# A change to a kernel

A Trainium2 kernel in Tile. Each change is traced through the code before it is run; then its result is given, and at the end why.

## The kernel

This version passes the check below.

~~~python
from contextlib import ExitStack
import concourse.bass as bass
import concourse.tile as tile
from concourse import mybir
from concourse.bass import ds, ts
from concourse.masks import make_identity
from concourse._compat import with_exitstack
F32 = mybir.dt.float32
AF = mybir.ActivationFunctionType
ALU = mybir.AluOpType
PSUM = bass.MemoryType.PSUM
P = 128
TB = 512
OFF = 4
EPS = 1e-5
PP0 = -1e38
@with_exitstack
def tile_rwkv_attn_hadamard_ffn(
    ctx: ExitStack,
    tc: tile.TileContext,
    x: bass.AP,
    vecs: bass.AP,
    wrT: bass.AP,
    wkT: bass.AP,
    wvT: bass.AP,
    woT: bass.AP,
    w1T: bass.AP,
    w2T: bass.AP,
    w3T: bass.AP,
    had: bass.AP,
    out: bass.AP,
    n_batch: int,
):
    nc = tc.nc
    NT, C = x.shape
    F = w1T.shape[1]
    NB = C // P
    NF = F // P
    NTT = TB // P
    n_chunks = NT // TB
    per_batch = n_chunks // n_batch
    const = ctx.enter_context(tc.tile_pool(name="const", bufs=1))
    xpool = ctx.enter_context(tc.tile_pool(name="xpool", bufs=2 * NTT))
    mixp = ctx.enter_context(tc.tile_pool(name="mixp", bufs=6))
    rkvp = ctx.enter_context(tc.tile_pool(name="rkvp", bufs=NB))
    one = ctx.enter_context(tc.tile_pool(name="one", bufs=1))
    hp = ctx.enter_context(tc.tile_pool(name="hp", bufs=2))
    small = ctx.enter_context(tc.tile_pool(name="small", bufs=3))
    ps = ctx.enter_context(tc.tile_pool(name="ps", bufs=4, space=PSUM))
    ps_acc = ctx.enter_context(tc.tile_pool(name="ps_acc", bufs=NTT, space=PSUM))
    def load_x(i):
        tiles = []
        for t in range(NTT):
            xt = xpool.tile([P, C], F32, tag="x", name=f"x_{i}_{t}")
            nc.sync.dma_start(out=xt, in_=x[ds(i * TB + t * P, P), :])
            tiles.append(xt)
        return tiles
    x_next = load_x(0)
    vec = const.tile([P, 5, NB], F32, name="vec")
    nc.sync.dma_start(out=vec, in_=vecs.rearrange("p (v c) -> p v c", v=5))
    def load_square(w, name):
        t = const.tile([P, NB, C], F32, name=name)
        nc.sync.dma_start(out=t, in_=w.rearrange("(b p) h -> p b h", p=P))
        return t
    wr, wk, wv = load_square(wrT, "wr"), load_square(wkT, "wk"), load_square(wvT, "wv")
    had_sb = const.tile([P, P], F32, name="had_sb")
    nc.sync.dma_start(out=had_sb, in_=had)
    w2 = []
    for j in range(NF):
        t = const.tile([P, C], F32, name=f"w2_{j}")
        nc.sync.dma_start(out=t, in_=w2T[ts(j, P), :])
        w2.append(t)
    w1, w3 = [], []
    NG = 4
    FG = F // NG
    for g in range(NG):
        for lst, w, nm in ((w1, w1T, "w1"), (w3, w3T, "w3")):
            t = const.tile([P, NB, FG], F32, name=f"{nm}_{g}")
            nc.sync.dma_start(out=t, in_=w[:, ts(g, FG)].rearrange("(b p) h -> p b h", p=P))
            lst.append(t)
    wo = load_square(woT, "wo")
    ident = const.tile([P, P], F32, name="ident")
    make_identity(nc, ident)
    neg_half = const.tile([P, 1], F32, name="neg_half")
    nc.gpsimd.memset(neg_half, -0.5)
    omm = const.tile([P, 3, NB], F32, name="omm")
    nc.vector.tensor_scalar(omm, vec[:, 0:3, :], -1.0, 1.0, ALU.mult, ALU.add)
    weff = const.tile([P, NB], F32, name="weff")
    nc.scalar.activation(weff, vec[:, 3, :], AF.Exp)
    nc.vector.tensor_scalar(weff, weff, -1.0, None, ALU.mult)
    carry = [const.tile([P, 3], F32, name=f"carry_{h}") for h in range(NB)]
    xnT = one.tile([P, NB, OFF + TB], F32, name="xnT")
    def layernorm(i, t, xt):
        stats = small.tile([P, nc.vector.BN_STATS_DIM], F32, tag="stats", name=f"st_{i}_{t}")
        mv = small.tile([P, nc.vector.BN_AGGR_DIM], F32, tag="mv", name=f"mv_{i}_{t}")
        rstd = small.tile([P, 1], F32, tag="rstd", name=f"rstd_{i}_{t}")
        nc.vector.bn_stats(out=stats, in_=xt)
        nc.vector.bn_aggr(out=mv, in_=stats)
        nc.vector.tensor_scalar(rstd, mv[:, 1:2], EPS, None, ALU.add)
        nc.gpsimd.tensor_tensor(rstd, rstd, neg_half, ALU.pow)
        xn = mixp.tile([P, C], F32, tag="mix", name=f"xn_{i}_{t}")
        nc.vector.tensor_scalar(xn, xt, mv[:, 0:1], rstd, ALU.subtract, ALU.mult)
        return xn
    def transposed(i, t, xn):
        pt = ps.tile([P, NB, P], F32, tag="mm", name=f"pt_{i}_{t}")
        for c in range(NB):
            nc.tensor.transpose(pt[:, c, :], xn[:, ts(c, P)], ident)
        nc.scalar.copy(xnT[:, :, ds(OFF + t * P, P)], pt)
    def token_before(i):
        if i % per_batch == 0:
            nc.vector.memset(xnT[:, :, OFF - 1 : OFF], 0.0)
        else:
            nc.vector.tensor_copy(xnT[:, :, OFF - 1 : OFF], xnT[:, :, OFF + TB - 1 : OFF + TB])
    def mixed(i, kind):
        tiles = []
        for c in range(NB):
            m = mixp.tile([P, TB], F32, tag="mix", name=f"mix_{i}_{kind}_{c}")
            nc.scalar.activation(m, xnT[:, c, OFF - 1 : OFF - 1 + TB], AF.Copy, scale=omm[:, kind, c : c + 1])
            nc.vector.scalar_tensor_tensor(
                m, xnT[:, c, OFF : OFF + TB], vec[:, kind, c : c + 1], m, ALU.mult, ALU.add
            )
            tiles.append(m)
        return tiles
    def projected(i, kind, mix):
        w, tag = ((wr, "r"), (wk, "k"), (wv, "v"))[kind]
        res = []
        for h in range(NB):
            pp = ps.tile([P, TB], F32, tag="mm", name=f"p{tag}_{i}_{h}")
            for c in range(NB):
                nc.tensor.matmul(pp, lhsT=w[:, c, ts(h, P)], rhs=mix[c], start=(c == 0), stop=(c == NB - 1))
            t = rkvp.tile([P, TB], F32, tag=tag, name=f"{tag}_{i}_{h}")
            if kind == 0:
                nc.scalar.activation(t, pp, AF.Sigmoid)
            else:
                nc.scalar.copy(t, pp)
            res.append(t)
        return res
    def wkv(i, h, r, k, v):
        w_h, u_h = weff[:, h : h + 1], vec[:, 4, h : h + 1]
        st = one.tile([P, 3, TB + 1], F32, tag="st", name=f"state_{i}_{h}")
        e = one.tile([P, 3, TB], F32, tag="e", name=f"e_{i}_{h}")
        pp, aa, bb = st[:, 0, :], st[:, 1, :], st[:, 2, :]
        pp0, pp1 = pp[:, 0:TB], pp[:, 1 : TB + 1]
        e1b, e2b, e1 = e[:, 0, :], e[:, 1, :], e[:, 2, :]
        tt, stt, scan = nc.vector.tensor_tensor, nc.vector.scalar_tensor_tensor, nc.vector.tensor_tensor_scan
        nc.vector.tensor_copy(st[:, :, 0:1], carry[h].unsqueeze(2))
        scan(pp1, w_h.to_broadcast([P, TB]), k, pp[:, 0:1], ALU.add, ALU.max)
        tt(e2b, k, pp1, ALU.subtract)
        stt(e1b, pp0, w_h, pp1, ALU.add, ALU.subtract)
        stt(e1, k, u_h, pp0, ALU.add, ALU.max)
        stt(k, k, u_h, e1, ALU.add, ALU.subtract)
        tt(e1, pp0, e1, ALU.subtract)
        nc.scalar.activation(e, e, AF.Exp)
        nc.scalar.activation(k, k, AF.Exp)
        yield
        tt(aa[:, 1 : TB + 1], e2b, v, ALU.mult)
        scan(aa[:, 1 : TB + 1], e1b, aa[:, 1 : TB + 1], aa[:, 0:1], ALU.mult, ALU.add)
        scan(bb[:, 1 : TB + 1], e1b, e2b, bb[:, 0:1], ALU.mult, ALU.add)
        nc.vector.tensor_copy(carry[h].unsqueeze(2), st[:, :, TB : TB + 1])
        tt(v, k, v, ALU.mult)
        yield
        num, den = e1b, e2b
        tt(den, e1, bb[:, 0:TB], ALU.mult)
        tt(den, den, k, ALU.add)
        nc.vector.reciprocal(den, den)
        tt(num, e1, aa[:, 0:TB], ALU.mult)
        tt(num, num, v, ALU.add)
        tt(r, r, num, ALU.mult)
        tt(r, r, den, ALU.mult)
        yield
    def up(i, j):
        g0, jj = j // (NF // NG), j % (NF // NG)
        pg = ps.tile([P, TB], F32, tag="mm", name=f"pg_{i}_{j}")
        pu = ps.tile([P, TB], F32, tag="mm", name=f"pu_{i}_{j}")
        for pt, w in ((pg, w1[g0]), (pu, w3[g0])):
            for c in range(NB):
                nc.tensor.matmul(
                    pt, lhsT=w[:, c, ts(jj, P)], rhs=xnT[:, c, OFF : OFF + TB], start=(c == 0), stop=(c == NB - 1)
                )
        hid = hp.tile([P, TB], F32, tag="hid", name=f"hid_{i}_{j}")
        nc.scalar.activation(hid, pg, AF.Sigmoid)
        nc.vector.tensor_tensor(hid, hid, pg, ALU.mult)
        nc.vector.tensor_tensor(hid, hid, pu, ALU.mult)
        return hid
    def down(j, hid, acc):
        for t in range(NTT):
            nc.tensor.matmul(acc[t], lhsT=hid[:, ts(t, P)], rhs=w2[j], start=(j == 0), stop=False)
    def fold_hadamard():
        cur = list(w2)
        spare = [mixp.tile([P, C], F32, tag="mix", name=f"fold_{s}") for s in range(2)]
        temps = list(spare)
        s = 1
        while s < NF:
            for a in range(NF):
                if a & s:
                    continue
                b = a | s
                d = spare.pop(0)
                nc.vector.tensor_tensor(d, cur[a], cur[b], ALU.subtract)
                nc.vector.tensor_tensor(cur[a], cur[a], cur[b], ALU.add)
                spare.append(cur[b])
                cur[b] = d
            s *= 2
        homes = [t for t in spare if not any(t is m for m in temps)]
        order = sorted(range(NF), key=lambda j: not any(cur[j] is m for m in temps))
        for j in order:
            home = homes.pop(0) if any(cur[j] is m for m in temps) else cur[j]
            pw = ps.tile([P, C], F32, tag="mm", name=f"pw_{j}")
            nc.tensor.matmul(pw, lhsT=had_sb, rhs=cur[j], start=True, stop=True)
            nc.scalar.mul(home, pw, 1.0 / float(F) ** 0.5)
            w2[j] = home
    token_before(0)
    for t in range(NTT):
        transposed(0, t, layernorm(0, t, x_next[t]))
    mix_r = mixed(0, 0)
    for i in range(n_chunks):
        x_cur = x_next
        if i % per_batch == 0:
            for h in range(NB):
                nc.vector.memset(carry[h][:, 0:1], PP0)
                nc.vector.memset(carry[h][:, 1:3], 0.0)
        r = projected(i, 0, mix_r)
        k = projected(i, 1, mixed(i, 1))
        v = projected(i, 2, mixed(i, 2))
        if i == 0:
            fold_hadamard()
        last = i + 1 == n_chunks
        if not last:
            x_next = load_x(i + 1)
        pieces = (None for h in range(NB) for _ in wkv(i, h, r[h], k[h], v[h]))
        acc = [ps_acc.tile([P, C], F32, tag="acc", name=f"acc_{i}_{t}") for t in range(NTT)]
        hid, xn = None, []
        for j in range(NF):
            new = up(i, j)
            next(pieces, None)
            if hid is not None:
                down(j - 1, hid, acc)
            hid = new
            if not last and j >= NF - NTT:
                xn.append(layernorm(i + 1, j - (NF - NTT), x_next[j - (NF - NTT)]))
        for _ in pieces:
            pass
        if not last:
            token_before(i + 1)
            for t in range(NTT):
                transposed(i + 1, t, xn[t])
            mix_r = mixed(i + 1, 0)
        down(NF - 1, hid, acc)
        for t in range(NTT):
            for h in range(NB):
                nc.tensor.matmul(acc[t], lhsT=r[h][:, ts(t, P)], rhs=wo[:, h, :], start=False, stop=(h == NB - 1))
            nc.vector.tensor_tensor(x_cur[t], acc[t], x_cur[t], ALU.add)
            nc.sync.dma_start(out=out[ds(i * TB + t * P, P), :], in_=x_cur[t])
def kernel(**inputs):
    import numpy as np
    import concourse.bacc as bacc
    from concourse.bass_utils import run_bass_kernel_spmd
    a = {n.split("_", 1)[1]: np.asarray(v) for n, v in inputs.items()}
    x = a["attn_x"]
    B, T, C = x.shape
    vecs = np.stack([a["attn_" + n] for n in ("mu_r", "mu_k", "mu_v", "wkv_w", "wkv_u")])
    vecs = vecs.reshape(5, C // P, P).transpose(2, 0, 1).reshape(P, 5 * (C // P))
    had = np.ones((1, 1), np.float32)
    while had.shape[0] < P:
        had = np.block([[had, had], [had, -had]])
    arrays = {
        "x": x.reshape(B * T, C),
        "vecs": vecs,
        "wrT": a["attn_Wr"].T,
        "wkT": a["attn_Wk"].T,
        "wvT": a["attn_Wv"].T,
        "woT": a["attn_Wo"].T,
        "w1T": a["ffn_W1"].T,
        "w2T": a["ffn_W2"].T,
        "w3T": a["ffn_W3"].T,
        "had": had,
    }
    arrays = {n: np.ascontiguousarray(v) for n, v in arrays.items()}
    nc = bacc.Bacc("TRN2", target_bir_lowering=False, num_devices=1)
    args = {
        n: nc.dram_tensor(n, v.shape, mybir.dt.from_np(v.dtype), kind="ExternalInput").ap() for n, v in arrays.items()
    }
    out = nc.dram_tensor("out", (B * T, C), F32, kind="ExternalOutput").ap()
    with tile.TileContext(nc) as tc:
        tile_rwkv_attn_hadamard_ffn(tc, **args, out=out, n_batch=B)
    r = run_bass_kernel_spmd(nc, [arrays], core_ids=[0])
    return r.results[0]["out"].reshape(B, T, C)
~~~

## The check

Each version is built for the chip and then run in the instruction-level simulator with its race detector on. The run must end, and the outputs must be finite and agree with the reference within bounds. A version can fail by a data race, a semaphore race, a deadlock, NaN or inf, wrong values, a read of memory that it has not written, or a refusal by the build. The simulator fills memory that was never written with NaN and refuses most reads of bytes that still belong to an earlier tile. Tile gives a tile its slot at its first write; tiles of one tag take their slots in the order in which the code first writes them, while other ready work may be reordered; a deadlock over slots is found when the kernel is built.

## Change 1, to the kernel above

~~~diff
--- before.py
+++ after.py
@@ -3,22 +3,33 @@
 import concourse.tile as tile
 from concourse import mybir
 from concourse.bass import ds, ts
-from concourse.masks import make_identity
 from concourse._compat import with_exitstack
 F32 = mybir.dt.float32
 AF = mybir.ActivationFunctionType
 ALU = mybir.AluOpType
 PSUM = bass.MemoryType.PSUM
+DRAM = bass.MemoryType.DRAM
 P = 128
-TB = 512
+H = 512
+TB = 2 * H
+TP = TB // P
 OFF = 4
 EPS = 1e-5
 PP0 = -1e38
+class InOrder:
+    def __init__(self, tc, engine):
+        self.tc, self.engine = tc, engine
+    def __getattr__(self, op):
+        issue = getattr(self.engine, op)
+        def ordered(*args, **kwargs):
+            return self.tc.keep_in_program_order(issue(*args, **kwargs))
+        return ordered
 @with_exitstack
 def tile_rwkv_attn_hadamard_ffn(
     ctx: ExitStack,
     tc: tile.TileContext,
     x: bass.AP,
+    xT: bass.AP,
     vecs: bass.AP,
     wrT: bass.AP,
     wkT: bass.AP,
@@ -28,229 +39,320 @@
     w2T: bass.AP,
     w3T: bass.AP,
     had: bass.AP,
-    out: bass.AP,
+    outT: bass.AP,
     n_batch: int,
 ):
     nc = tc.nc
     NT, C = x.shape
     F = w1T.shape[1]
     NB = C // P
+    KH = NB // 2
     NF = F // P
-    NTT = TB // P
-    n_chunks = NT // TB
-    per_batch = n_chunks // n_batch
+    ND = NF + NB
+    n_blocks = NT // TB
+    per_batch = n_blocks // n_batch
+    pe, dve, act, pool, sp = (InOrder(tc, e) for e in (nc.tensor, nc.vector, nc.scalar, nc.gpsimd, nc.sync))
     const = ctx.enter_context(tc.tile_pool(name="const", bufs=1))
-    xpool = ctx.enter_context(tc.tile_pool(name="xpool", bufs=2 * NTT))
-    mixp = ctx.enter_context(tc.tile_pool(name="mixp", bufs=6))
-    rkvp = ctx.enter_context(tc.tile_pool(name="rkvp", bufs=NB))
-    one = ctx.enter_context(tc.tile_pool(name="one", bufs=1))
-    hp = ctx.enter_context(tc.tile_pool(name="hp", bufs=2))
-    small = ctx.enter_context(tc.tile_pool(name="small", bufs=3))
-    ps = ctx.enter_context(tc.tile_pool(name="ps", bufs=4, space=PSUM))
-    ps_acc = ctx.enter_context(tc.tile_pool(name="ps_acc", bufs=NTT, space=PSUM))
-    def load_x(i):
-        tiles = []
-        for t in range(NTT):
-            xt = xpool.tile([P, C], F32, tag="x", name=f"x_{i}_{t}")
-            nc.sync.dma_start(out=xt, in_=x[ds(i * TB + t * P, P), :])
-            tiles.append(xt)
-        return tiles
-    x_next = load_x(0)
+    ring_a = ctx.enter_context(tc.tile_pool(name="ring_a", bufs=3))
+    ring_b = ctx.enter_context(tc.tile_pool(name="ring_b", bufs=2))
+    small = ctx.enter_context(tc.tile_pool(name="small", bufs=2))
+    ps = ctx.enter_context(tc.tile_pool(name="ps", bufs=1, space=PSUM))
+    dram = ctx.enter_context(tc.tile_pool(name="dram", bufs=1, space=DRAM))
+    up_w = dram.tile([NF, P, 7, KH, P], F32, name="up_w")
+    down_w = dram.tile([NB, P, NF, P], F32, name="down_w")
+    stat_d = dram.tile([n_blocks, 2, TB], F32, name="stat_d")
+    hid = const.tile([P, NF, TB], F32, name="hid")
+    xnT = const.tile([P, NB, OFF + TB], F32, name="xnT")
+    tf = const.tile([P, 4, KH, H], F32, name="tf")
+    r_sb, k_sb, v_sb = (const.tile([P, NB, TB], F32, name=n) for n in ("r_sb", "k_sb", "v_sb"))
+    sa, sb = (const.tile([P, OFF + TB], F32, name=n) for n in ("sa", "sb"))
+    e1b, e1 = (const.tile([P, TB], F32, name=n) for n in ("e1b", "e1"))
+    banks = [ps.tile([P, H], F32, name=f"bank{b}") for b in range(8)]
+    turn = [0]
+    def bank():
+        turn[0] += 1
+        return banks[(turn[0] - 1) % 8]
+    x_tok = k_sb.rearrange("p b t -> p (b t)").rearrange("p (t c) -> p t c", c=C)
+    spread = v_sb[:, 0:2, :]
+    stage = [v_sb[:, 2 + s // 2, ts(s % 2, H)] for s in range(4)]
+    mix_of = {1: tf.rearrange("p f k t -> p (f k t)").rearrange("p (b t) -> p b t", t=TB)}
+    mix_of[2], mix_of[0] = hid[:, NF // 2 : NF // 2 + NB, :], hid[:, NF // 2 + NB : NF, :]
     vec = const.tile([P, 5, NB], F32, name="vec")
-    nc.sync.dma_start(out=vec, in_=vecs.rearrange("p (v c) -> p v c", v=5))
-    def load_square(w, name):
-        t = const.tile([P, NB, C], F32, name=name)
-        nc.sync.dma_start(out=t, in_=w.rearrange("(b p) h -> p b h", p=P))
-        return t
-    wr, wk, wv = load_square(wrT, "wr"), load_square(wkT, "wk"), load_square(wvT, "wv")
+    omm = const.tile([P, 3, NB], F32, name="omm")
+    weff = const.tile([P, NB], F32, name="weff")
     had_sb = const.tile([P, P], F32, name="had_sb")
-    nc.sync.dma_start(out=had_sb, in_=had)
-    w2 = []
-    for j in range(NF):
-        t = const.tile([P, C], F32, name=f"w2_{j}")
-        nc.sync.dma_start(out=t, in_=w2T[ts(j, P), :])
-        w2.append(t)
-    w1, w3 = [], []
-    NG = 4
-    FG = F // NG
-    for g in range(NG):
-        for lst, w, nm in ((w1, w1T, "w1"), (w3, w3T, "w3")):
-            t = const.tile([P, NB, FG], F32, name=f"{nm}_{g}")
-            nc.sync.dma_start(out=t, in_=w[:, ts(g, FG)].rearrange("(b p) h -> p b h", p=P))
-            lst.append(t)
-    wo = load_square(woT, "wo")
-    ident = const.tile([P, P], F32, name="ident")
-    make_identity(nc, ident)
-    neg_half = const.tile([P, 1], F32, name="neg_half")
-    nc.gpsimd.memset(neg_half, -0.5)
-    omm = const.tile([P, 3, NB], F32, name="omm")
-    nc.vector.tensor_scalar(omm, vec[:, 0:3, :], -1.0, 1.0, ALU.mult, ALU.add)
-    weff = const.tile([P, NB], F32, name="weff")
-    nc.scalar.activation(weff, vec[:, 3, :], AF.Exp)
-    nc.vector.tensor_scalar(weff, weff, -1.0, None, ALU.mult)
-    carry = [const.tile([P, 3], F32, name=f"carry_{h}") for h in range(NB)]
-    xnT = one.tile([P, NB, OFF + TB], F32, name="xnT")
-    def layernorm(i, t, xt):
-        stats = small.tile([P, nc.vector.BN_STATS_DIM], F32, tag="stats", name=f"st_{i}_{t}")
-        mv = small.tile([P, nc.vector.BN_AGGR_DIM], F32, tag="mv", name=f"mv_{i}_{t}")
-        rstd = small.tile([P, 1], F32, tag="rstd", name=f"rstd_{i}_{t}")
-        nc.vector.bn_stats(out=stats, in_=xt)
-        nc.vector.bn_aggr(out=mv, in_=stats)
-        nc.vector.tensor_scalar(rstd, mv[:, 1:2], EPS, None, ALU.add)
-        nc.gpsimd.tensor_tensor(rstd, rstd, neg_half, ALU.pow)
-        xn = mixp.tile([P, C], F32, tag="mix", name=f"xn_{i}_{t}")
-        nc.vector.tensor_scalar(xn, xt, mv[:, 0:1], rstd, ALU.subtract, ALU.mult)
-        return xn
-    def transposed(i, t, xn):
-        pt = ps.tile([P, NB, P], F32, tag="mm", name=f"pt_{i}_{t}")
-        for c in range(NB):
-            nc.tensor.transpose(pt[:, c, :], xn[:, ts(c, P)], ident)
-        nc.scalar.copy(xnT[:, :, ds(OFF + t * P, P)], pt)
+    neg_half = const.tile([P, TP], F32, name="neg_half")
+    carry = const.tile([P, NB, 3], F32, name="carry")
+    def load_tokens(i):
+        sp.dma_start(out=x_tok, in_=x[ds(i * TB, TB), :].rearrange("(p t) c -> p t c", p=P))
+    def load_channels(i):
+        sp.dma_start(out=xnT[:, :, OFF : OFF + TB], in_=xT[:, ds(i * TB, TB)].rearrange("(b p) t -> p b t", p=P))
+    def statistics(i):
+        st = small.tile([P, TP, nc.vector.BN_STATS_DIM], F32, tag="st", name=f"st_{i}")
+        mv = small.tile([P, TP, nc.vector.BN_AGGR_DIM], F32, tag="mv", name=f"mv_{i}")
+        rs = small.tile([P, 2, TP], F32, tag="rs", name=f"rs_{i}")
+        for t in range(TP):
+            dve.bn_stats(out=st[:, t, :], in_=x_tok[:, t, :])
+        for t in range(TP):
+            dve.bn_aggr(out=mv[:, t, :], in_=st[:, t, :])
+        dve.tensor_scalar(rs[:, 0, :], mv[:, :, 1], EPS, None, ALU.add)
+        pool.tensor_tensor(rs[:, 0, :], rs[:, 0, :], neg_half, ALU.pow)
+        dve.scalar_tensor_tensor(rs[:, 1, :], mv[:, :, 0], -1.0, rs[:, 0, :], ALU.mult, ALU.mult)
+        sp.dma_start(out=stat_d[i].rearrange("s (p t) -> p s t", p=P), in_=rs)
+        sp.dma_start(out=spread, in_=stat_d[i].unsqueeze(0).to_broadcast([P, 2, TB]))
     def token_before(i):
         if i % per_batch == 0:
-            nc.vector.memset(xnT[:, :, OFF - 1 : OFF], 0.0)
+            dve.memset(xnT[:, :, OFF - 1 : OFF], 0.0)
         else:
-            nc.vector.tensor_copy(xnT[:, :, OFF - 1 : OFF], xnT[:, :, OFF + TB - 1 : OFF + TB])
-    def mixed(i, kind):
-        tiles = []
-        for c in range(NB):
-            m = mixp.tile([P, TB], F32, tag="mix", name=f"mix_{i}_{kind}_{c}")
-            nc.scalar.activation(m, xnT[:, c, OFF - 1 : OFF - 1 + TB], AF.Copy, scale=omm[:, kind, c : c + 1])
-            nc.vector.scalar_tensor_tensor(
-                m, xnT[:, c, OFF : OFF + TB], vec[:, kind, c : c + 1], m, ALU.mult, ALU.add
+            dve.tensor_copy(xnT[:, :, OFF - 1 : OFF], xnT[:, :, OFF + TB - 1 : OFF + TB])
+    def normalize():
+        for b in range(NB):
+            eng = dve if b < KH else pool
+            for s, op in ((0, ALU.mult), (1, ALU.add)):
+                xb = xnT[:, b, OFF : OFF + TB]
+                eng.tensor_tensor(xb, xb, spread[:, s, :], op)
+    def mixed(kind):
+        m = mix_of[kind]
+        for b in range(NB):
+            act.activation(m[:, b, :], xnT[:, b, OFF - 1 : OFF - 1 + TB], AF.Copy, scale=omm[:, kind, b : b + 1])
+            dve.scalar_tensor_tensor(
+                m[:, b, :], xnT[:, b, OFF : OFF + TB], vec[:, kind, b : b + 1], m[:, b, :], ALU.mult, ALU.add
             )
-            tiles.append(m)
-        return tiles
-    def projected(i, kind, mix):
-        w, tag = ((wr, "r"), (wk, "k"), (wv, "v"))[kind]
-        res = []
-        for h in range(NB):
-            pp = ps.tile([P, TB], F32, tag="mm", name=f"p{tag}_{i}_{h}")
-            for c in range(NB):
-                nc.tensor.matmul(pp, lhsT=w[:, c, ts(h, P)], rhs=mix[c], start=(c == 0), stop=(c == NB - 1))
-            t = rkvp.tile([P, TB], F32, tag=tag, name=f"{tag}_{i}_{h}")
-            if kind == 0:
-                nc.scalar.activation(t, pp, AF.Sigmoid)
-            else:
-                nc.scalar.copy(t, pp)
-            res.append(t)
-        return res
-    def wkv(i, h, r, k, v):
+    def load_square(i, kind):
+        t = ring_b.tile([P, NB, C], F32, tag="b", name=f"w_{i}_{kind}")
+        sp.dma_start(out=t, in_=(wrT, wkT, wvT)[kind].rearrange("(b p) h -> p b h", p=P))
+        return t
+    def projected(kind, w, h, half):
+        pt = bank()
+        for b in range(NB):
+            pe.matmul(
+                pt, lhsT=w[:, b, ts(h, P)], rhs=mix_of[kind][:, b, ts(half, H)], start=(b == 0), stop=(b == NB - 1)
+            )
+        dst = (r_sb, k_sb, v_sb)[kind][:, h, ts(half, H)]
+        if kind == 0:
+            act.activation(dst, pt, AF.Tanh, scale=0.5)
+        else:
+            act.copy(dst, pt)
+    def wkv(h):
         w_h, u_h = weff[:, h : h + 1], vec[:, 4, h : h + 1]
-        st = one.tile([P, 3, TB + 1], F32, tag="st", name=f"state_{i}_{h}")
-        e = one.tile([P, 3, TB], F32, tag="e", name=f"e_{i}_{h}")
-        pp, aa, bb = st[:, 0, :], st[:, 1, :], st[:, 2, :]
-        pp0, pp1 = pp[:, 0:TB], pp[:, 1 : TB + 1]
-        e1b, e2b, e1 = e[:, 0, :], e[:, 1, :], e[:, 2, :]
-        tt, stt, scan = nc.vector.tensor_tensor, nc.vector.scalar_tensor_tensor, nc.vector.tensor_tensor_scan
-        nc.vector.tensor_copy(st[:, :, 0:1], carry[h].unsqueeze(2))
-        scan(pp1, w_h.to_broadcast([P, TB]), k, pp[:, 0:1], ALU.add, ALU.max)
-        tt(e2b, k, pp1, ALU.subtract)
-        stt(e1b, pp0, w_h, pp1, ALU.add, ALU.subtract)
-        stt(e1, k, u_h, pp0, ALU.add, ALU.max)
+        r, k, v = r_sb[:, h, :], k_sb[:, h, :], v_sb[:, h, :]
+        a0, a1, b0, b1 = sa[:, OFF - 1 : OFF - 1 + TB], sa[:, OFF : OFF + TB], sb[:, OFF - 1 : OFF - 1 + TB], sb[:, OFF : OFF + TB]
+        first_a, first_b, last_a, last_b = a0[:, 0:1], b0[:, 0:1], a1[:, TB - 1 : TB], b1[:, TB - 1 : TB]
+        tt, stt, scan, copy = dve.tensor_tensor, dve.scalar_tensor_tensor, dve.tensor_tensor_scan, dve.tensor_copy
+        cy = [carry[:, h, n : n + 1] for n in range(3)]
+        def exp(t):
+            act.activation(t, t, AF.Exp)
+        copy(first_a, cy[0])
+        scan(a1, w_h.to_broadcast([P, TB]), k, first_a, ALU.add, ALU.max)
+        tt(b1, k, a1, ALU.subtract)
+        yield
+        stt(e1b, a0, w_h, a1, ALU.add, ALU.subtract)
+        stt(e1, k, u_h, a0, ALU.add, ALU.max)
         stt(k, k, u_h, e1, ALU.add, ALU.subtract)
-        tt(e1, pp0, e1, ALU.subtract)
-        nc.scalar.activation(e, e, AF.Exp)
-        nc.scalar.activation(k, k, AF.Exp)
-        yield
-        tt(aa[:, 1 : TB + 1], e2b, v, ALU.mult)
-        scan(aa[:, 1 : TB + 1], e1b, aa[:, 1 : TB + 1], aa[:, 0:1], ALU.mult, ALU.add)
-        scan(bb[:, 1 : TB + 1], e1b, e2b, bb[:, 0:1], ALU.mult, ALU.add)
-        nc.vector.tensor_copy(carry[h].unsqueeze(2), st[:, :, TB : TB + 1])
+        tt(e1, a0, e1, ALU.subtract)
+        copy(cy[0], last_a)
+        yield
+        exp(b1)
+        exp(e1b)
+        yield
+        copy(first_a, cy[1])
+        tt(a1, b1, v, ALU.mult)
+        scan(a1, e1b, a1, first_a, ALU.mult, ALU.add)
+        copy(cy[1], last_a)
+        yield
+        exp(k)
+        exp(e1)
+        yield
+        copy(first_b, cy[2])
+        scan(b1, e1b, b1, first_b, ALU.mult, ALU.add)
+        copy(cy[2], last_b)
         tt(v, k, v, ALU.mult)
         yield
-        num, den = e1b, e2b
-        tt(den, e1, bb[:, 0:TB], ALU.mult)
+        num, den = e1, e1b
+        tt(den, e1, b0, ALU.mult)
         tt(den, den, k, ALU.add)
-        nc.vector.reciprocal(den, den)
-        tt(num, e1, aa[:, 0:TB], ALU.mult)
+        dve.reciprocal(den[:, 0:H], den[:, 0:H])
+        yield
+        dve.reciprocal(den[:, H:TB], den[:, H:TB])
+        yield
+        tt(num, e1, a0, ALU.mult)
         tt(num, num, v, ALU.add)
-        tt(r, r, num, ALU.mult)
-        tt(r, r, den, ALU.mult)
-        yield
-    def up(i, j):
-        g0, jj = j // (NF // NG), j % (NF // NG)
-        pg = ps.tile([P, TB], F32, tag="mm", name=f"pg_{i}_{j}")
-        pu = ps.tile([P, TB], F32, tag="mm", name=f"pu_{i}_{j}")
-        for pt, w in ((pg, w1[g0]), (pu, w3[g0])):
-            for c in range(NB):
-                nc.tensor.matmul(
-                    pt, lhsT=w[:, c, ts(jj, P)], rhs=xnT[:, c, OFF : OFF + TB], start=(c == 0), stop=(c == NB - 1)
+        stt(r, r, 1.0, num, ALU.add, ALU.mult)
+        stt(r, r, 0.5, den, ALU.mult, ALU.mult)
+        yield
+    def half_of(kh, half):
+        return xnT[:, kh * KH : (kh + 1) * KH, OFF + half * H : OFF + (half + 1) * H]
+    b11, b12, b21, b22 = half_of(0, 0), half_of(0, 1), half_of(1, 0), half_of(1, 1)
+    t1, t2, t3, t4 = (tf[:, n] for n in range(4))
+    def token_forms():
+        sub = ALU.subtract
+        pool.tensor_tensor(t1, b12, b11, sub)
+        pool.tensor_tensor(t2, b22, t1, sub)
+        pool.tensor_tensor(t3, b22, b12, sub)
+        pool.tensor_tensor(t4, b21, t2, sub)
+    def load_forms(i, j):
+        t = ring_a.tile([P, 7, KH, P], F32, tag="a", name=f"up_{i}_{j}")
+        if i:
+            sp.dma_start(out=t, in_=up_w[j])
+            return t
+        for n, w, kh in ((0, w1T, 0), (1, w1T, 1), (6, w3T, 0), (3, w3T, 1)):
+            src = w[kh * KH * P : (kh + 1) * KH * P, ts(j, P)]
+            sp.dma_start(out=t[:, n], in_=src.rearrange("(b p) h -> p b h", p=P))
+        sub = ALU.subtract
+        pool.tensor_tensor(t[:, 4], t[:, 6], t[:, 3], ALU.add)
+        pool.tensor_tensor(t[:, 5], t[:, 4], t[:, 0], sub)
+        pool.tensor_tensor(t[:, 2], t[:, 1], t[:, 5], sub)
+        pool.tensor_tensor(t[:, 6], t[:, 0], t[:, 6], sub)
+        return t
+    def up(i, j, w, tail, step):
+        if i == 0:
+            sp.dma_start(out=up_w[j], in_=w)
+        def product(pt, form, right, start):
+            for b in range(KH):
+                pe.matmul(
+                    pt, lhsT=w[:, form, b, :], rhs=right[:, b, :], start=start and b == 0, stop=b == KH - 1,
+                    skip_group_check=True,
                 )
-        hid = hp.tile([P, TB], F32, tag="hid", name=f"hid_{i}_{j}")
-        nc.scalar.activation(hid, pg, AF.Sigmoid)
-        nc.vector.tensor_tensor(hid, hid, pg, ALU.mult)
-        nc.vector.tensor_tensor(hid, hid, pu, ALU.mult)
-        return hid
-    def down(j, hid, acc):
-        for t in range(NTT):
-            nc.tensor.matmul(acc[t], lhsT=hid[:, ts(t, P)], rhs=w2[j], start=(j == 0), stop=False)
+        h0, h1 = hid[:, j, 0:H], hid[:, j, H:TB]
+        s5 = small.tile([P, H], F32, tag="s5", name=f"s5_{i}_{j}")
+        pa, pf, pb, pc, pd = (bank() for _ in range(5))
+        product(pa, 0, b11, True)
+        act.copy(pb, pa)
+        product(pf, 4, t1, True)
+        act.copy(s5, pf)
+        product(pb, 5, t2, False)
+        act.copy(pc, pb)
+        for f in tail:
+            f()
+        product(pa, 1, b21, False)
+        act.activation(h0, pa, AF.Tanh, scale=0.5)
+        product(pb, 6, t3, False)
+        act.copy(pd, pb)
+        dve.scalar_tensor_tensor(h0, h0, 1.0, pa, ALU.add, ALU.mult)
+        step()
+        dve.tensor_tensor(pb, pb, s5, ALU.add)
+        product(pc, 2, b22, False)
+        dve.tensor_tensor(pc, pc, s5, ALU.add)
+        product(pd, 3, t4, False)
+        step()
+        return (
+            lambda: act.activation(h1, pc, AF.Tanh, scale=0.5),
+            lambda: dve.tensor_tensor(h0, h0, pd, ALU.mult),
+            lambda: dve.scalar_tensor_tensor(h1, h1, 1.0, pc, ALU.add, ALU.mult),
+            lambda: dve.tensor_tensor(h1, h1, pb, ALU.mult),
+        )
     def fold_hadamard():
-        cur = list(w2)
-        spare = [mixp.tile([P, C], F32, tag="mix", name=f"fold_{s}") for s in range(2)]
-        temps = list(spare)
-        s = 1
-        while s < NF:
-            for a in range(NF):
-                if a & s:
-                    continue
-                b = a | s
-                d = spare.pop(0)
-                nc.vector.tensor_tensor(d, cur[a], cur[b], ALU.subtract)
-                nc.vector.tensor_tensor(cur[a], cur[a], cur[b], ALU.add)
-                spare.append(cur[b])
-                cur[b] = d
-            s *= 2
-        homes = [t for t in spare if not any(t is m for m in temps)]
-        order = sorted(range(NF), key=lambda j: not any(cur[j] is m for m in temps))
-        for j in order:
-            home = homes.pop(0) if any(cur[j] is m for m in temps) else cur[j]
-            pw = ps.tile([P, C], F32, tag="mm", name=f"pw_{j}")
-            nc.tensor.matmul(pw, lhsT=had_sb, rhs=cur[j], start=True, stop=True)
-            nc.scalar.mul(home, pw, 1.0 / float(F) ** 0.5)
-            w2[j] = home
+        Q = C // 2
+        area = hid[:, 0:5, :].rearrange("p a t -> p (a t)")[:, 0 : (NF + 2) * Q].rearrange("p (s q) -> p s q", q=Q)
+        for q in range(2):
+            sp.dma_start(out=area[:, 0:NF, :], in_=w2T[:, ts(q, Q)].rearrange("(j p) c -> p j c", p=P))
+            cur, spare = list(range(NF)), [NF, NF + 1]
+            s = 1
+            while s < NF:
+                for a in range(NF):
+                    if a & s:
+                        continue
+                    b = a | s
+                    d = spare.pop(0)
+                    xa, xb = area[:, cur[a], :], area[:, cur[b], :]
+                    dve.tensor_tensor(area[:, d, :], xa, xb, ALU.subtract)
+                    dve.tensor_tensor(xa, xa, xb, ALU.add)
+                    spare.append(cur[b])
+                    cur[b] = d
+                s *= 2
+                yield
+            for n in range(NF // 2 + 1):
+                pair = area[:, 2 * n : 2 * n + 2, :].rearrange("p s q -> p (s q)")
+                pt = bank()
+                pe.matmul(pt, lhsT=had_sb, rhs=pair, start=True, stop=True)
+                act.mul(pair, pt, 0.5 / float(F) ** 0.5)
+            for j in range(NF):
+                src = area[:, cur[j], :].rearrange("p (m c) -> p m c", c=P)
+                sp.dma_start(out=down_w[2 * q : 2 * q + 2, :, j, :].rearrange("m p c -> p m c"), in_=src)
+            yield
+    def load_down(i, m):
+        t = ring_b.tile([P, ND, P], F32, tag="b", name=f"dw_{i}_{m}")
+        sp.dma_start(out=t[:, 0:NF, :], in_=down_w[m])
+        sp.dma_start(out=t[:, NF:ND, :], in_=woT[:, ts(m, P)].rearrange("(b p) c -> p b c", p=P))
+        return t
+    def down(i, m, half, w):
+        slot = 2 * (m % 2) + half
+        res = stage[slot]
+        sp.dma_start(out=res, in_=xT[ts(m, P), ds(i * TB + half * H, H)])
+        pt = bank()
+        for n in range(ND):
+            right = hid[:, n, ts(half, H)] if n < NF else r_sb[:, n - NF, ts(half, H)]
+            pe.matmul(pt, lhsT=w[:, n, :], rhs=right, start=(n == 0), stop=(n == ND - 1))
+        dve.tensor_tensor(res, pt, res, ALU.add)
+        sp.dma_start(out=outT[ts(m, P), ds(i * TB + half * H, H)], in_=res)
+    load_tokens(0)
+    load_channels(0)
+    sp.dma_start(out=vec, in_=vecs.rearrange("p (v c) -> p v c", v=5))
+    sp.dma_start(out=had_sb, in_=had)
+    w_next = load_square(0, 1)
+    pool.memset(neg_half, -0.5)
+    statistics(0)
+    dve.tensor_scalar(omm, vec[:, 0:3, :], -1.0, 1.0, ALU.mult, ALU.add)
+    act.activation(weff, vec[:, 3, :], AF.Exp)
+    dve.tensor_scalar(weff, weff, -1.0, None, ALU.mult)
     token_before(0)
-    for t in range(NTT):
-        transposed(0, t, layernorm(0, t, x_next[t]))
-    mix_r = mixed(0, 0)
-    for i in range(n_chunks):
-        x_cur = x_next
+    normalize()
+    mixed(1)
+    fold = fold_hadamard()
+    for i in range(n_blocks):
+        last = i + 1 == n_blocks
         if i % per_batch == 0:
-            for h in range(NB):
-                nc.vector.memset(carry[h][:, 0:1], PP0)
-                nc.vector.memset(carry[h][:, 1:3], 0.0)
-        r = projected(i, 0, mix_r)
-        k = projected(i, 1, mixed(i, 1))
-        v = projected(i, 2, mixed(i, 2))
-        if i == 0:
-            fold_hadamard()
-        last = i + 1 == n_chunks
-        if not last:
-            x_next = load_x(i + 1)
-        pieces = (None for h in range(NB) for _ in wkv(i, h, r[h], k[h], v[h]))
-        acc = [ps_acc.tile([P, C], F32, tag="acc", name=f"acc_{i}_{t}") for t in range(NTT)]
-        hid, xn = None, []
+            dve.memset(carry[:, :, 0:1], PP0)
+            dve.memset(carry[:, :, 1:3], 0.0)
+        pieces = (None for h in range(NB) for _ in wkv(h))
+        def step():
+            next(pieces, None)
+        for kind, after in ((1, 2), (2, 0), (0, None)):
+            w = w_next
+            if after is not None:
+                w_next = load_square(i, after)
+                mixed(after)
+            if kind == 2:
+                token_forms()
+            for n in range(2 * NB):
+                projected(kind, w, n // 2, n % 2)
+                if i == 0 and kind != 1 and n % 2:
+                    next(fold, None)
+                if i and kind == 2 and n in (2, 5):
+                    step()
+                if i and kind == 0 and n in (1, 4, 7):
+                    step()
+        for _ in fold:
+            pass
+        forms = [load_forms(i, 0), load_forms(i, 1)]
+        tail = ()
         for j in range(NF):
-            new = up(i, j)
-            next(pieces, None)
-            if hid is not None:
-                down(j - 1, hid, acc)
-            hid = new
-            if not last and j >= NF - NTT:
-                xn.append(layernorm(i + 1, j - (NF - NTT), x_next[j - (NF - NTT)]))
+            if j + 2 < NF:
+                forms.append(load_forms(i, j + 2))
+            if j == NF - 2:
+                w_next = load_down(i, 0)
+            tail = up(i, j, forms[j], tail, step)
+        for f in tail:
+            f()
         for _ in pieces:
             pass
         if not last:
-            token_before(i + 1)
-            for t in range(NTT):
-                transposed(i + 1, t, xn[t])
-            mix_r = mixed(i + 1, 0)
-        down(NF - 1, hid, acc)
-        for t in range(NTT):
-            for h in range(NB):
-                nc.tensor.matmul(acc[t], lhsT=r[h][:, ts(t, P)], rhs=wo[:, h, :], start=False, stop=(h == NB - 1))
-            nc.vector.tensor_tensor(x_cur[t], acc[t], x_cur[t], ALU.add)
-            nc.sync.dma_start(out=out[ds(i * TB + t * P, P), :], in_=x_cur[t])
+            load_tokens(i + 1)
+        for m in range(NB):
+            w = w_next
+            w_next = load_down(i, m + 1) if m + 1 < NB else None if last else load_square(i + 1, 1)
+            for half in range(2):
+                down(i, m, half, w)
+                if last:
+                    continue
+                if (m, half) == (0, 0):
+                    token_before(i + 1)
+                    load_channels(i + 1)
+                    statistics(i + 1)
+                if (m, half) == (1, 1):
+                    normalize()
+                if (m, half) == (2, 1):
+                    mixed(1)
 def kernel(**inputs):
     import numpy as np
     import concourse.bacc as bacc
@@ -265,6 +367,7 @@
         had = np.block([[had, had], [had, -had]])
     arrays = {
         "x": x.reshape(B * T, C),
+        "xT": x.reshape(B * T, C).T,
         "vecs": vecs,
         "wrT": a["attn_Wr"].T,
         "wkT": a["attn_Wk"].T,
@@ -280,8 +383,8 @@
     args = {
         n: nc.dram_tensor(n, v.shape, mybir.dt.from_np(v.dtype), kind="ExternalInput").ap() for n, v in arrays.items()
     }
-    out = nc.dram_tensor("out", (B * T, C), F32, kind="ExternalOutput").ap()
+    out = nc.dram_tensor("out", (C, B * T), F32, kind="ExternalOutput").ap()
     with tile.TileContext(nc) as tc:
-        tile_rwkv_attn_hadamard_ffn(tc, **args, out=out, n_batch=B)
+        tile_rwkv_attn_hadamard_ffn(tc, **args, outT=out, n_batch=B)
     r = run_bass_kernel_spmd(nc, [arrays], core_ids=[0])
-    return r.results[0]["out"].reshape(B, T, C)
+    return r.results[0]["out"].T.reshape(B, T, C)
~~~

### Trace

1. Inventory, in diff order.
 - Header: `make_identity` is dropped. `DRAM`, `H=512`, `TB=1024`, `TP=8` and the `InOrder` wrapper (every wrapped op goes through `tc.keep_in_program_order`) are added.
 - Signature: `xT` in, `outT` out (transposed).
 - Pools: `ring_a` (3), `ring_b` (2, tag "b"), `small` (2), `ps` with eight one-bank tiles, and DRAM tiles `up_w`, `down_w`, `stat_d`.
 - Aliases: `x_tok` on `k_sb`, `spread` and `stage` on `v_sb`, `mix_of` on `tf` and `hid`.
 - Layernorm becomes `statistics` + DRAM broadcast + `normalize`. `wkv` uses `sa`, `sb`, `e1b`, `e1`.
 - `up` becomes seven products over five banks. `fold_hadamard` is a generator in `hid`. `down` emits channel-major output.
 - Host: `xT` is passed and the output is transposed back.

2. Shapes. `mix_of[0]` = `hid[:, NF // 2 + NB : NF, :]` must hold NB rows. With C=512 (NB=4), NF=16 gives rows 12..15, and `mix_of[2]` takes 8..11. The fold area is 18·256=4608 of 5·1024=5120 elements, rows 0..4, disjoint from both. The inputs' T is not printed; the rest assumes it is a multiple of 1024.

3. Space, in bytes per partition: hid 65536, xnT 16448, tf 16384, r/k/v 49152, sa+sb 8224, e1b+e1 8192, small constants about 740, ring_a 3·7168=21504, ring_b 2·10240=20480, small about 2·2368=4736. The sum is about 191,400 against about 212,900. It fits. PSUM is 8·2 KiB, exactly eight banks. Do the eight `bufs=1` tiles share a slot? The passing `carry_{h}` tiles in a `bufs=1` pool stayed live together under distinct names, and these names are distinct too.

4. Can slots deadlock under forced order? ring_b runs w1, w2, w0, dw0, dw1, dw2, dw3, next w1. `load_square(i, 0)` needs w1's slot, whose readers are kind 1's matmuls, already written. `load_down(i, 0)` needs w2's slot; `load_down(i, 1)` needs w0's; m=1's load needs dw0's, read in `down(i, 0, ...)`. Every needed reader precedes its load. ring_a: at j, `load_forms(i, j + 2)` needs the slot of j−1, whose products and `up_w` store sit in `up(j-1)`. s5 has two slots and its readers end inside its own `up`. No backward wait exists.

5. Are the products right? Forms: 0=A11, 1=A12, 3=A22, 6=A21 as loaded; 4=A21+A22, 5=form4−A11, 2=A12−form5, then 6=A11−A21, after form 4 has read the old 6. All seven are written before `dma_start(out=up_w[j], in_=w)`. Token side: t1=B12−B11, t2=B22−t1, t3=B22−B12, t4=B21−t2.
 - pa = P1+A12·B21 = C11. pb = P1+P6 = U2, copied to pc.
 - pb + P7 = U3, copied to pd. pb + s5 = C22. pc + P3 + s5 = C12. pd + A22·t4 = U3 − A22·(t2−B21) = C21.
 Row 1 is W1 (gate) and row 2 is W3. h0 uses pa and pd, h1 uses pc and pb, which is consistent. The missing 0.5 of the tanh form of silu sits in `0.5 / float(F) ** 0.5`.

6. `act.copy(pb, pa)` followed by `product(pb, 5, t2, False)` adds onto ScalarE data. Does it add or overwrite? The Trainium skill's PSUM page states that ScalarE writes leave the written bits alone, and that a matmul without the first flag accumulates where the bit is set. Every bank is full width, and block 0 issues 24 projections plus 18 fold matmuls before the first `up`, so all eight banks have had 512-column, 128-partition matmuls and their bits are set. Any later start=True matmul clears and then sets the same full width. pc and pd follow the same reasoning, so the seed is added.

7. Bank rotation. With `up(j)` on x..x+4, `up(j+1)` takes x+5, x+6, x+7, x, x+1. The deferred tail reads pb=x+2, pc=x+3, pd=x+4, untouched in `up(j+1)`. `up(j+2)` starts at x+2, after the tail in program order. The last tail runs before `down`. Concurrent engines on one bank are kept apart by Tile's tracking of the bank tile. `dve.tensor_tensor(pb, pb, s5, ...)` has one PSUM input, and GpSimd never receives a bank.

8. wkv. `scan(a1, ..., first_a)` writes running maxima; `a0` is the shifted view. `copy(cy[0], last_a)` saves the last maximum before `tt(a1, b1, v, ALU.mult)` overwrites it. `b1` holds e2b, is read for `a1 = b1*v`, then is scanned in place. `den` replaces e1b only after both scans, and `num` replaces e1 after `tt(den, e1, b0, ...)`. r ends as (tanh+1)·num·0.5·den, which is sigmoid·num/den. Could early steps read v or r too soon? In blocks i≥1, five steps run during kinds 2 and 0. The fourth piece reads `v_sb[:, 0]` at kind 0, after all of v; r is read only in the ninth. The leftover pieces drain before `load_tokens(i + 1)`.

9. Aliases across blocks.
 - `load_tokens(i + 1)` overwrites `k_sb` after the drain. `statistics(i + 1)` overwrites `v_sb[:, 0:2]` while `stage` uses rows 2..3, so they are disjoint.
 - `token_before(i + 1)` copies the old normalized last column before `load_channels` overwrites; column OFF−1 lies outside `normalize`'s range.
 - `mixed(1)` writes `tf` after the ups read t1..t4; `token_forms` comes after kind 1's projections.
 - `mixed(2)` and `mixed(0)` write `hid` after every `down`.
 The views belong to the same tiles, so Tile sees these hazards.

10. Fold. The first two differences take slots 16 and 17, so all 18 slots are written before the nine pair matmuls, including two spare ones whose results are unused. `d = xa - xb` precedes the in-place sum. The stores use `cur[j]` with two m per q, matching `load_down`. Ten yields against eight early calls; `for _ in fold` finishes before the ups.

11. DRAM round trips. `stat_d[i]` is written as `s (p t) -> p s t`, matching token order p·8+t, and read back broadcast. The Trainium skill's DMA page warns that two DMAs on one queue are not ordered, so SP order alone would not do. `stat_d`, `up_w` and `down_w` are pool tiles, so their write-then-read pairs get Tile's semaphores.

12. Unseen: the bodies of `keep_in_program_order` and `skip_group_check`. Nothing printed contradicts their use.

13. Weighing. No certain fault was found. The riskiest access is the start=False accumulation onto ScalarE-seeded banks; it is closed by full-width `bank()` tiles already written by the projections. A pass is expected, with residual risk in the unseen builder calls.

Verdict before the run: it passes the check (chance of passing: 86 in 100).

### Result

The version passed the check. It also gave the right result on a Trainium2 chip.

## Why change 1 passed

A near version produced NaN or inf:

~~~text
NonfiniteError: up_w_72 has 229376 nan elements, 100%
~~~

From that version to this one (the hunks that bear on the fault; 8 others are left out):

~~~diff
--- before.py
+++ after.py
@@ -200,5 +205,7 @@
         pool.tensor_tensor(t[:, 6], t[:, 0], t[:, 6], sub)
         return t
-    def up(i, j, w, tail, steps):
+    def up(i, j, w, tail, step):
+        if i == 0:
+            sp.dma_start(out=up_w[j], in_=w)
         def product(pt, form, right, start):
             for b in range(KH):
~~~

Blocks after the first take their weight forms from DRAM: in `load_forms`, `if i:` leads to `sp.dma_start(out=t, in_=up_w[j])`. The only writer of `up_w` is the pair of lines at the head of `up`: `if i == 0:` and `sp.dma_start(out=up_w[j], in_=w)`. The near version lacks that pair and has no other store to `up_w`, so its first read in block 1 meets DRAM never written, which the simulator fills with NaN. The message fits: P·7·KH·P = 128·7·2·128 = 229376 elements, exactly one `up_w[j]` slice, and 100% are nan.

The rule, that memory must be written before it is read, comes from the check and the message.

In the passing version block 0 calls `up` for every `j`, so all NF slices are stored. The four subtractions and additions of `load_forms` precede the store, so all seven forms are complete. `up_w` is a pool tile, so Tile orders store before load with semaphores; the DMA page says that sharing a queue would not.

On a chip the near version would multiply by whatever DRAM held; not run. The passing version gave the right result there.

The trace in hindsight. The forecast was right. Steps 4, 5 and 11 decided the `up_w` path: the store sits in `up`, all seven forms precede it, and the write-then-read pair is ordered. Step 13 named the seeded PSUM accumulation as riskiest instead; the near run says nothing about that.

Step 3 is false: "The sum is about 191,400". Its own terms, with 736 bytes of constants, add to 211,392, leaving about 1,400 bytes below about 212,800 before padding. It still fits, narrowly. Its sizes rest on a guessed C=512 and NF=16; 229376 supports KH=2.

The pass settles, for the build and this run, step 12's doubts about `keep_in_program_order` and `skip_group_check`. The chip run supports step 6's seeded accumulation.

To carry over. When a change computes data in the first block and reloads it from a DRAM scratch tile in later blocks, find the store that fills every slice read, and check that it follows the last write to its source.
